# A change to a kernel

A Trainium2 kernel in raw Bass. Each change is traced through the code before it is run; then its result is given, and at the end why.

## The inputs

The reference program's inputs, by name, type and shape:

~~~text
x: float32 [4, 512, 320]
ctx_768: float32 [4, 512, 192]
L0_xattn_g1: float32 [320]
L0_xattn_be1: float32 [320]
L0_xattn_wq1: float32 [320, 1280]
L0_xattn_wk1: float32 [320, 1280]
L0_xattn_wv1: float32 [320, 1280]
L0_xattn_wo1: float32 [1280, 320]
L0_xattn_bo1: float32 [320]
L0_xattn_g2: float32 [320]
L0_xattn_be2: float32 [320]
L0_xattn_wq2: float32 [320, 1280]
L0_xattn_wk2: float32 [192, 1280]
L0_xattn_wv2: float32 [192, 1280]
L0_xattn_wo2: float32 [1280, 320]
L0_xattn_bo2: float32 [320]
L0_xattn_g3: float32 [320]
L0_xattn_be3: float32 [320]
L0_xattn_w_ff1: float32 [320, 2560]
L0_xattn_b_ff1: float32 [2560]
L0_xattn_w_ff2: float32 [1280, 320]
L0_xattn_b_ff2: float32 [320]
L1_xattn_n1_g: float32 [320]
L1_xattn_n1_b: float32 [320]
L1_xattn_q1: float32 [320, 320]
L1_xattn_k1: float32 [320, 320]
L1_xattn_v1: float32 [320, 320]
L1_xattn_o1_w: float32 [320, 320]
L1_xattn_o1_b: float32 [320]
L1_xattn_n2_g: float32 [320]
L1_xattn_n2_b: float32 [320]
L1_xattn_q2: float32 [320, 320]
L1_xattn_k2: float32 [192, 320]
L1_xattn_v2: float32 [192, 320]
L1_xattn_o2_w: float32 [320, 320]
L1_xattn_o2_b: float32 [320]
L1_xattn_n3_g: float32 [320]
L1_xattn_n3_b: float32 [320]
L1_xattn_ff_w1: float32 [320, 2560]
L1_xattn_ff_b1: float32 [2560]
L1_xattn_ff_w2: float32 [1280, 320]
L1_xattn_ff_b2: float32 [320]
L2_xattn_w_q: float32 [320, 320]
L2_xattn_w_k: float32 [320, 192]
L2_xattn_w_v: float32 [320, 192]
L2_xattn_w_k_dis: float32 [320, 192]
L2_xattn_w_v_dis: float32 [320, 192]
L2_xattn_w_gate: float32 [1, 192]
L2_xattn_b_gate: float32 [1]
L2_xattn_anat_gate_logit: float32 []
L2_xattn_dis_gate_logit: float32 []
L2_xattn_w_out: float32 [320, 320]
L2_xattn_b_out: float32 [320]
L3_xattn_Wq: float32 [320, 320]
L3_xattn_Wk: float32 [192, 320]
L3_xattn_Wv: float32 [192, 320]
L3_xattn_Wo: float32 [320, 320]
L3_xattn_bo: float32 [320]
~~~

## The kernel

This version passes the check below. Parts that the changes do not touch are left out, as marked.

~~~python
from contextlib import ExitStack
import concourse.bass as bass
from concourse import mybir
F32 = mybir.dt.float32
BF16 = mybir.dt.bfloat16
ALU = mybir.AluOpType
ACT = mybir.ActivationFunctionType
AX = mybir.AxisListType
P = 128
B = 4
N = 512
TB = N // P
D = 320
# ... lines 14 to 25 left out
class Memory:
    def __init__(self, nc, ctx):
        def sb(name, shape, dt=F32):
            return ctx.enter_context(nc.sbuf_tensor(name, shape, dt))
        self.x = sb("x_res", [P, B * TB, D])
        self.weights = sb("weights", [P, 10944])
        self.heads = sb("heads", [P, 10752])
        self.values = sb("values", [P, 5200])
        self.mixed = sb("mixed", [P, 10 * N])
        self.probs = sb("probs", [P, 2, TB, N])
# ... lines 36 to 40 left out
        self.sel = sb("sel", [P, P], BF16)
        self.mask = sb("mask", [P, 8])
        self.nmT = sb("nmT", [P, 2, N], BF16)
        self.ones = sb("ones", [P, 64])
        self.rec = sb("rec", [P, N])
        self.ox = sb("ox", [P, N])
        self.stats = sb("stats", [P, TB, 6])
        self.mv = sb("mv", [P, TB, 2])
        self.rstd = sb("rstd", [P, TB])
        self.vare = sb("vare", [P, TB])
# ... lines 51 to 54 left out
        self.bo_row = sb("bo_row", [P, D])
        self.ysum = sb("ysum", [P, 2, D])
        self.QUAD = ctx.enter_context(nc.psum_tensor("bank0", [P, 4, 512], F32))
        self.pair = [self.QUAD[:, 0:2, :], self.QUAD[:, 2:4, :], ctx.enter_context(nc.psum_tensor("bank4", [P, 2, 512], F32))]
        self.bank = [self.pair[i // 2][:, i % 2, :] for i in range(6)]
        self.bank += [ctx.enter_context(nc.psum_tensor(f"bank{i}", [P, 512], F32)) for i in (6, 7)]
# ... lines 61 to 70 stand in the diff
        self.XB = self.bank[6:8]
class Stage:
    def __init__(self, nc, ctx, name, index, like=None, **kw):
        self.name, self.index, self.nc, self.ctx = name, index, nc, ctx
# ... lines 75 to 77 left out
        self.prm = kw
        self.tag = name
        self.w_in = ctx.enter_context(nc.semaphore(f"{name}_w_in"))
    def sem(self, what):
        if what not in self.sems:
            self.sems[what] = self.ctx.enter_context(self.nc.semaphore(f"{self.name}_{what}"))
        return self.sems[what]
def program(nc, io):
    with ExitStack() as ctx:
        M = Memory(nc, ctx)
        stats, mv, vare, rstd, xn, xcopy = (ctx.enter_context(nc.semaphore(n)) for n in ("stats", "mv", "vare", "rstd", "xn", "xcopy"))
# ... lines 89 to 100 left out
        stages = [
# ... lines 102 to 117 left out
        def views(s):
# ... lines 119 to 126 left out
            if s.kind == "att" and p["big"]:
                nk = 2 if p["cross"] else 3
                w0 = 7040 if p["cross"] else 0
                v["wv"] = M.weights[:, w0:w0 + nk * 1280].rearrange("p (c f) -> p c f", c=nk)
                v["wo"] = M.weights[:, 3840:3840 + 10 * D].rearrange("p (c f) -> p c f", c=10)
                v["bo"] = M.weights[:, 9600:9920] if p["cross"] else M.bo_row[:, :]
                v["g"] = M.weights[:, 9920:9923] if p["cross"] else M.g_col[:, :]
# ... lines 134 to 147 stand in the diff
                v["OT"] = M.mixed[:, 0:1536].rearrange("p (c n) -> p c n", c=3)
                v["On"] = M.mixed[:, 1536:2816].rearrange("p (t f) -> p t f", t=TB)
                return v
            v["wq"] = M.weights[:, 0:1152].rearrange("p (c f) -> p c f", c=3)
            v["wk"] = M.weights[:, 1152:2304].rearrange("p (c f) -> p c f", c=3)
            v["wv"] = M.weights[:, 2304:3264].rearrange("p (c f) -> p c f", c=3)
# ... lines 154 to 170 left out
        V = {s.name: views(s) for s in stages}
# ... lines 172 to 175 left out
        def load_weights(sp, s):
# ... lines 177 to 184 left out
            def load_chunks(dst, src, chunks):
                full = len([1 for _, w in chunks if w == P])
# ... lines 187 to 202 left out
            if s.kind == "ff":
                load(M.b1_col[:, :], p["b1"])
                s.n_loads = n
                for k, (j0, j1) in enumerate(FF_BLOCKS):
                    for half in range(2):
                        f = slice(half * DFF + j0 * P, half * DFF + j1 * P)
                        sp.dma_start(v["w1"][:, 0:2, f], p["w1"][0:2 * P, f].rearrange("(c p) f -> p c f", p=P)).then_inc(s.sem(f"w1_{k}"), 16)
                        rows = slice(0, 64) if half else slice(64, P)
                        sp.dma_start(v["w1"][rows, 2, f], p["w1"][2 * P:D, f]).then_inc(s.sem(f"w1_{k}"), 16)
                sp.dma_start(v["wo"], p["wo"].rearrange("(c p) f -> p c f", p=P)).then_inc(s.sem("wo_in"), 16)
# ... lines 213 to 260 left out
        def norm_apply(t, batch):
            nc.vector.tensor_scalar(M.xn[:, t, 0:D], M.x[:, batch * TB + t, :], M.mv[:, t, 0:1], M.rstd[:, t:t + 1],
                                    ALU.subtract, ALU.mult)
            nc.vector.tensor_scalar(M.xn[:, t, D:D + 64], M.x[:, batch * TB + t, 2 * P:D], M.mv[:, t, 0:1], M.rstd[:, t:t + 1],
                                    ALU.subtract, ALU.mult).then_inc(xn, 1)
# ... lines 266 to 327 left out
        def kvT(s):
            return M.cT if s.prm["cross"] else M.hT
# ... lines 330 to 344 left out
                    last = nc.tensor.matmul(M.SM[t % 2][:, 0:D], v["OT"][0:w, c, t * P:t * P + P], v["wo"][0:w, c, :],
                                            start=c == 0, stop=c == nch - 1)
# ... lines 347 to 351 left out
                nc.scalar.copy(v["OT"][0:w, c, :], M.PJ[c % 2][0:w, :]).then_inc(s.sem("ot"), 1)
        def out_dve(dve, s, b):
            for t in range(TB):
                dve.wait_ge(s.sem("y"), after(b, TB, t + 1))
                nc.vector.tensor_tensor(M.ysum[:, t % 2, :], M.SM[t % 2][:, 0:D], M.bo_row[:, :], ALU.add).then_inc(s.sem("ysum"), 1)
# ... lines 357 to 359 left out
        class Turns:
            def __init__(self, name, stages, banks, steps):
# ... lines 362 to 367 left out
                for n in range(-1, self.N + 1):
                    for i in range(steps):
                        for item in self.step_items(n, i):
                            bank = len(self.place) % len(banks)
                            self.place[item] = (bank, count[bank])
                            count[bank] += 1
            def sem(self, what):
                if what not in self.sems:
                    self.sems[what] = ctx.enter_context(nc.semaphore(f"{self.name}_{what}"))
                return self.sems[what]
            def wait(self, eng, what, value):
                if value > 0:
                    eng.wait_ge(self.sem(what), value)
            def bank_of(self, item, n):
                return self.banks[self.place[item, n][0]]
            def wait_free(self, pe, item, n):
                bank, k = self.place[item, n]
                self.wait(pe, f"free{bank}", k)
            def wait_full(self, eng, item, n):
                if (item, n) in self.place:
                    bank, k = self.place[item, n]
                    eng.wait_ge(self.sem(f"full{bank}"), k + 1)
            def wait_out(self, eng, item, n):
                if (item, n) in self.place:
                    bank, k = self.place[item, n]
                    eng.wait_ge(self.sem(f"free{bank}"), k + 1)
            def full(self, item, n):
                return self.sem(f"full{self.place[item, n][0]}")
            def free(self, item, n):
                return self.sem(f"free{self.place[item, n][0]}")
        def n_view(r, n):
            return V[r.work[n][0].name]
        def loaded(eng, s):
            eng.wait_ge(s.w_in, 16 * s.n_loads)
# ... lines 402 to 468 stand in the diff
            nc.vector.tensor_reduce(v["negm"][:, U % 2, qb, :].rearrange("p (g k) -> p g k", g=2)[:, :, 0], M.ROWS[:, :, :], AX.X, ALU.max,
                                    negate=True).then_inc(r.sem("max"), 1)
        def w_negm_pe(pe, r, n, u):
            v, item = n_view(r, n), f"negm{u}"
            r.wait_free(pe, item, n)
            r.wait(pe, "max", 4 * (10 * n + u) + 4)
            for qb in range(TB):
                last = nc.tensor.transpose(r.bank_of(item, n)[:, qb * P:qb * P + P], v["negm"][:, (10 * n + u) % 2, qb, :], M.ident[:, :])
            last.then_inc(r.full(item, n), 1)
        def w_negm_act(act, r, n, u):
# ... lines 479 to 490 stand in the diff
            if U >= 2:
                r.wait_full(pool, f"den{(U - 2) % 10}", (U - 2) // 10)
            r.wait(pool, "exp", 4 * U + 2)
            nc.gpsimd.tensor_tensor(ps, pr[:, 0, :, :], pr[:, 1, :, :], ALU.add).then_inc(r.sem("part"), 1)
            for k in (2, 3):
# ... lines 496 to 522 stand in the diff
            r.wait(pe, "part", 3 * U + 3)
            for g in range(2):
                last = nc.tensor.matmul(r.bank_of(item, n)[64 * g:64 * g + 64, :], M.ones[:, :], v["psum"][:, U % 2, g, :], start=True, stop=True)
            last.then_inc(r.full(item, n), 1)
        def w_den_act(act, r, n, u):
            item = f"den{u}"
            r.wait(act, "rcp", 4 * (10 * n + u))
            r.wait_full(act, item, n)
            nc.scalar.copy(M.ox[:, :], r.bank_of(item, n)[:, :]).then_inc(r.free(item, n), 1)
        def w_recip_dve(dve, r, n, u, j):
            c = slice(j * P, j * P + P)
            if j == 0:
                r.wait_out(dve, f"den{u}", n)
                r.wait(dve, "on", 10 * n + u)
            nc.vector.reciprocal(M.rec[:, c], M.ox[:, c]).then_inc(r.sem("rcp"), 1)
# ... lines 538 to 545 stand in the diff
            s, v, U = r.work[n][0], n_view(r, n), 10 * n + u
            q, k, w, kT = r.bank_of(f"Q{u}", n), r.bank_of(f"K{u}", n), v["wqk"][U % 2], kvT(s)
            r.wait(pe, f"wqk{U % 2}", 16 * (U // 2 + 1))
            if u == 0:
                r.wait_out(pe, "T2", n)
                r.wait_out(pe, "C1", n)
            r.wait_free(pe, f"Q{u}", n)
            r.wait_free(pe, f"K{u}", n)
            nc.tensor.matmul(q[:, :], w[0:64, 2, :], M.hT[0:64, 2, :], start=True, stop=False)
            nc.tensor.matmul(k[:, :], w[64:P, 2, :], kT[64:P, last_chunk(s), :], start=True, stop=False)
        def w_QK_rest(pe, r, n, u):
            s, v, U = r.work[n][0], n_view(r, n), 10 * n + u
            q, k, w, kT, last_k = r.bank_of(f"Q{u}", n), r.bank_of(f"K{u}", n), v["wqk"][U % 2], kvT(s), last_chunk(s)
            for e in range(2):
                last = nc.tensor.matmul(q[:, :], w[:, e, :], M.hT[:, e, :], start=False, stop=e == 1)
            last.then_inc(r.full(f"Q{u}", n), 1)
            for e in range(last_k):
                last = nc.tensor.matmul(k[:, :], w[:, 3 + e, :], kT[:, e, :], start=False, stop=e == last_k - 1)
# ... lines 564 to 574 stand in the diff
            banks = [r.bank_of(f"V{j}_{t}", n) for j in range(2)]
            pe.wait_ge(s.sem("wv_in" + s.tag), 48)
            if t == 0:
                r.wait_out(pe, "T2", n)
                r.wait_out(pe, "C1", n)
            for j in range(2):
                r.wait_free(pe, f"V{j}_{t}", n)
            for j in range(2):
                strip = slice(64 * j, 64 * j + 64)
                nc.tensor.matmul(banks[j][:, :], kT[strip, c, tt], wv[strip, c, 512 * j:512 * j + 512], start=True, stop=False)
        def w_V_rest(pe, r, n, t):
            s, v = r.work[n][0], n_view(r, n)
            kT, tt, wv, c = kvT(s), slice(t * P, t * P + P), v["wv"], last_chunk(s)
            banks = [r.bank_of(f"V{j}_{t}", n) for j in range(2)]
            for j in range(2):
# ... lines 590 to 610 stand in the diff
            s, v, item = r.work[n][0], n_view(r, n), f"y{t}"
            r.wait_free(pe, item, n)
# ... lines 613 to 619 stand in the diff
            r.wait_full(dve, item, n)
            dve.wait_ge(s.sem("gb" + s.tag), 48)
            nc.vector.tensor_tensor(M.ysum[:, t % 2, :], r.bank_of(item, n)[:, 0:D], v["bo"], ALU.add).then_inc(r.free(item, n), 1)
            r.wait_out(dve, item, n)
            at = M.x[:, b * TB + t, :]
            nc.vector.tensor_tensor(at, M.ysum[:, t % 2, :], at, ALU.add).then_inc(x_done, 1)
        def w_T_pe(pe, r, n, c):
# ... lines 627 to 632 left out
            last.then_inc(r.full(item, n), 1)
        def w_T_act(act, r, n, c):
# ... lines 635 to 639 left out
            nc.scalar.activation(M.hT[:, c, :], r.bank_of(item, n)[:, :], ACT.Identity, bias=v["be"][:, c:c + 1],
                                 scale=v["g"][:, c:c + 1]).then_inc(r.free(item, n), 1)
        def w_C_pe(pe, r, n, c):
            item, a = f"C{c}", 128 * c
            r.wait_free(pe, item, n)
            if c == 0:
                r.wait(pe, "ctx_in", 32 * sum(r.cross[0:n + 1]))
            for t in range(TB):
                last = nc.tensor.transpose(r.bank_of(item, n)[:, t * P:t * P + P], M.ctx_in[:, t, a:a + P], M.ident[:, :])
            last.then_inc(r.full(item, n), 1)
        def w_C_act(act, r, n, c):
# ... lines 651 to 779 stand in the diff
                    w_sum_pool(pool, r, n, u)
                    if u == 3:
                        norm_pool(pool, n + 1)
        def wide_sync(sp, r):
            def pair_weights(U):
                n, u = U // 10, U % 10
                if U >= 2:
                    r.wait_full(sp, f"K{(U - 2) % 10}", (U - 2) // 10)
# ... lines 788 to 790 left out
            def columns(s):
# ... lines 792 to 794 left out
                sp.dma_start(v["bo"], p["bo"].rearrange("(a d) -> a d", a=1).broadcast_to([P, D])).then_inc(s.sem("gb" + s.tag), 16)
            def values(s):
                v, wv = V[s.name], s.prm["wv"]
                c = 1 if s.prm["cross"] else 2
                sp.dma_start(v["wv"][:, 0:c, :], wv[0:c * P, :].rearrange("(c p) f -> p c f", p=P)).then_inc(s.sem("wv_in" + s.tag), 16)
                sp.dma_start(v["wv"][0:64, c, :], wv[c * P:c * P + 64, :]).then_inc(s.sem("wv_in" + s.tag), 16)
                sp.dma_start(v["wv"][64:P, c, 512:1024], wv[c * P:c * P + 64, 512:1024]).then_inc(s.sem("wv_in" + s.tag), 16)
            def out(s):
                sp.dma_start(V[s.name]["wo"], s.prm["wo"].rearrange("(c p) f -> p c f", p=P)).then_inc(s.sem("wo_in" + s.tag), 16)
# ... lines 804 to 813 left out
            for U in range(2, 10 * r.N):
                n, u = U // 10, U % 10
                pair_weights(U)
                if u == 5 and n + 1 < r.N and r.cross[n + 1]:
                    r.wait_full(sp, "C1", n)
# ... lines 819 to 821 left out
                if U == 10 * B + 8:
                    r.wait_full(sp, "y3", B - 1)
# ... lines 824 to 826 left out
        class Run(Turns):
            def step_items(self, n, i):
                u, kb = i // 4, i % 4
                items = []
# ... lines 831 to 867 left out
        def cols_pe(pe, r, n, i):
# ... lines 869 to 871 left out
            for g in range(4):
                strip = slice(32 * g, 32 * g + 32)
                if g % 2 == 0:
                    r.wait(pe, "exp", 2 * (20 * n + i) - 1 + g // 2)
                last = nc.tensor.matmul(M.QUAD[:, g, :], v["KT"][strip, u, kb * P:kb * P + P], v["QT"][strip, u, :], start=True, stop=True)
            last.then_inc(r.sem("cols"), 1)
        def rows_pe4(pe, r, n, i, k):
# ... lines 879 to 888 left out
            for j in range(2):
                strip = slice(32 * (2 * half + j), 32 * (2 * half + j) + 32)
                last = nc.tensor.matmul(M.ROWS4[:, j, :], v["QB"][strip, u, qb * P:qb * P + P], v["KB"][strip, u, :], start=True, stop=True)
            last.then_inc(r.sem("rows"), 1)
        def rows_dve4(dve, r, n, i, k):
# ... lines 894 to 902 left out
            tile, at = (2, 16 - 16 * half) if u == 4 else (u % 2, 16 - 16 * (u % 2))
            nc.vector.tensor_reduce(v["negm"][:, tile, qb, 64 * half:64 * half + 64].rearrange("p (g k) -> p g k", g=2)[:, :, at], M.ROWS4[:, :, :],
                                    AX.X, ALU.max, negate=True).then_inc(r.sem("max"), 1)
        def exp_act4(act, r, n, i):
# ... lines 907 to 913 left out
            for h in range(2):
                nc.scalar.activation(v["probs"][g % slots][:, 2 * h:2 * h + 2, :], M.QUAD[:, 2 * h:2 * h + 2, :], ACT.Exp,
                                     scale=float(r.work[n][0].prm["dh"]) ** -0.5).then_inc(r.sem("exp"), 1)
# ... lines 917 to 921 left out
                last = nc.tensor.transpose(r.bank_of(item, n)[:, qb * P:qb * P + P], v["negm"][:, 2 if u == 4 else u % 2, qb, :], M.ident[:, :])
# ... lines 923 to 927 left out
            nc.vector.tensor_tensor(v["QT"][:, u, :], r.bank_of(item, n)[:, :], v["QT"][:, u, :], ALU.add).then_inc(r.free(item, n), 1)
# ... lines 929 to 939 left out
                    last = nc.tensor.matmul(r.bank_of(item, n)[32 * g:32 * g + 32, :], v["V"][n % 2][:, kb, 4 * u + g, :],
                                            v["probs"][(20 * n + 4 * u + kb) % slots][:, g, :], start=kb == 0, stop=kb == TB - 1)
# ... lines 942 to 954 left out
        def turn_dve4(dve, r, n, u):
            v, item = n_view(r, n), f"turn{u}"
            out = r.bank_of(item, n)[:, :].rearrange("p (t g d) -> p t g d", t=TB, g=4)
            rec = M.rec[:, 0:16].rearrange("p (t g) -> p t g", t=TB)
# ... lines 959 to 985 left out
                last = nc.tensor.matmul(r.bank_of(item, n)[:, 0:D], v["OT"][0:w, c, t * P:t * P + P], v["wo"][0:w, c, :], start=c == 0, stop=c == 2)
            last.then_inc(r.full(item, n), 1)
        def y_dve4(dve, r, n, t):
# ... lines 989 to 992 left out
            at = M.x[:, b * TB + t, :]
# ... lines 994 to 1043 left out
        def Q_act4(act, r, n, c):
# ... lines 1045 to 1048 left out
            for u, which in ((2 * c, 0), (2 * c + 1, 1)) if c < 2 else ((4, 2),):
                last = nc.scalar.activation(v["QT"][:, u, :], r.bank_of(item, n)[:, :], ACT.Identity, bias=M.mask[:, 6:7],
                                            scale=M.mask[:, which:which + 1])
# ... lines 1052 to 1088 left out
                last = nc.tensor.matmul(r.bank_of(item, n)[:, 0:D], kvT(s)[0:ew, e, t * P:t * P + P], v["wv"][0:ew, e, :],
                                        start=e == 0, stop=e == len(ch) - 1)
# ... lines 1091 to 1236 left out
        def narrow_dve(dve, r):
# ... lines 1238 to 1241 left out
                nc.vector.memset(n_view(r, 0)["V"][k][:, :, :, 16:32], 1.0).then_inc(r.sem("v_ones"), 1)
            nc.vector.memset(n_view(r, 0)["negm"][:, :, :, :], 0.0).then_inc(r.sem("negm_zero"), 1)
            r.wait(dve, "negm_zero", 1)
            for n in range(-1, r.N + 1):
                now, new, old = 0 <= n < r.N, n + 1 < r.N, 0 <= n - 1
                norm = ln and n + 2 <= r.N
                for i in range(20):
# ... lines 1249 to 1269 left out
                    if norm:
                        k, at = next_norm(r, n + 2)
# ... lines 1272 to 1311 left out
                sp.dma_start(V[s.name]["wo"][0:w, c, :], s.prm["wo"][a:a + w, :]).then_inc(s.sem("wo_in"), 16)
# ... lines 1313 to 1390 left out
                    nc.vector.scalar_tensor_tensor(out=v["OT"][:, j, :], in0=M.PJ[j % 2][:, :], scalar=M.b1_col[:, j:j + 1],
                                                   in1=v["gate"][:, j % 2, :], op0=ALU.add, op1=ALU.mult).then_inc(s.sem("ot"), 1)
# ... lines 1393 to 1448 left out
                        pe.wait_ge(s.sem("on"), after(b, TB, qb))
# ... lines 1450 to 1452 left out
                pe.wait_ge(s.sem("on"), after(b, TB, TB))
                out_pe(pe, s, b)
        def gated_act(act, s):
            v = V[s.name]
            for b in range(s.first, s.first + B):
# ... lines 1458 to 1464 left out
                def exponential(qb):
                    act.wait_ge(s.sem("sub"), after(b, 2 * TB, 2 * qb + 2))
                    nc.scalar.activation(G["S"][:, qb % 2, :, :], G["S"][:, qb % 2, :, :], ACT.Exp,
                                         scale=float(s.prm["dh"]) ** -0.5).then_inc(s.sem("e"), 1)
# ... lines 1469 to 1478 left out
        def gated_dve(dve, s):
# ... lines 1480 to 1492 left out
            for b in range(s.first, s.first + B):
                start(dve, s, b)
                dve.wait_ge(s.sem("in_evac" + s.tag), after(b - s.first, 5, 5))
                for e, (_, w) in enumerate(CCH):
                    for name, at in (("ctD", 0), ("ctA", NTOK)):
                        dst = G[name][0:w, e, :].rearrange("p (r k) -> p r k", r=4)[:, :, at:at + NTOK]
                        nc.vector.tensor_copy(dst, M.cT[0:w, e, at:at + NTOK].unsqueeze(1).broadcast_to([w, 4, NTOK])).then_inc(s.sem("tok"), 1)
# ... lines 1500 to 1505 left out
                nc.vector.tensor_scalar(gv[:, 1:2], gv[:, 0:1], 1.0 / NTOK, sc[:, 0:1], ALU.mult, ALU.add).then_inc(ch, 1)
# ... lines 1507 to 1510 left out
                for g in range(4):
                    q = slice(32 * g, 32 * g + 32)
                    nc.vector.tensor_copy(G["Vbd"][q, :, 16 * g:16 * g + 16],
                                          M.SM[1][q, 0:D].rearrange("p (c k) -> p c k", c=5)[:, :, 16 * g:16 * g + 16]).then_inc(s.sem("vbd"), 1)
# ... lines 1515 to 1518 left out
                for qb in range(TB):
# ... lines 1520 to 1528 left out
                        nc.vector.tensor_tensor(G["S"][:, qb % 2, g0:g0 + ng, :], src.rearrange("p (g k) -> p g k", k=NTOK),
                                                G["mx"][:, g0:g0 + ng].unsqueeze(2).broadcast_to([P, ng, NTOK]), ALU.subtract).then_inc(s.sem("sub"), 1)
# ... lines 1531 to 1536 left out
                    nc.vector.tensor_tensor(G["sum"][:, :].rearrange("p (h k) -> p h k", k=2), G["fac"][:, :].rearrange("p (h k) -> p h k", k=2),
                                            gv[:, 8:10].unsqueeze(1).broadcast_to([P, HEADS, 2]), ALU.mult).then_inc(ch, 1)
                    dve.wait_ge(ch, after(b, 3 + 3 * TB, 3 + 3 * qb + 3))
                    nc.vector.tensor_tensor(G["S"][:, qb % 2, :, :], G["S"][:, qb % 2, :, :], G["sum"][:, :].unsqueeze(2).broadcast_to([P, 40, NTOK]),
                                            ALU.mult).then_inc(s.sem("p"), 1)
                norm_next_dve(dve, s, b)
                out_dve(dve, s, b)
        def simple_sync(sp, s):
            load_weights(sp, s)
            if s.prm["cross"]:
# ... lines 1547 to 1553 stand in the diff
            sp.dma_start(M.x[:, 0:TB, :], io["x"][0:N, :].rearrange("(t p) d -> p t d", p=P)).then_inc(x_first, 16)
            for s in stages:
                if s.index in runs:
                    (wide_sync if s.index == 0 else narrow_sync)(sp, runs[s.index])
                elif s.kind != "att":
                    simple_sync(sp, s)
            sp.wait_ge(x_done, X_IN + len(stages) * NX)
# ... lines 1561 to 1563 left out
        def _(pool):
# ... lines 1565 to 1567 left out
            nc.gpsimd.memset(M.nmT[:, :, :], 0.0).then_inc(consts0, 1)
            nc.gpsimd.memset(M.sel[:, :], 0.0).then_inc(consts0, 1)
            pool.wait_ge(consts0, 3)
            nc.gpsimd.affine_select(out=M.ident[:, :], in_=M.ident[:, :], compare_op=ALU.not_equal, fill=1.0, base=0,
                                    pattern=[[-1, P]], channel_multiplier=1).then_inc(consts, 1)
            pool.wait_ge(consts, 1)
            for k, row in enumerate((0, 64)):
                quadrant = slice(32 * (row // 32), 32 * (row // 32) + 32)
                nc.gpsimd.affine_select(out=M.sel[quadrant, :], in_=M.sel[quadrant, :], compare_op=ALU.not_equal, fill=1.0,
                                        base=-(row % 32), pattern=[[0, P]], channel_multiplier=1).then_inc(consts, 1)
                pool.wait_ge(consts, k + 2)
            norm_pool(pool, 0)
            for s in stages:
                if s.index * B == LN_BATCHES:
                    hold(pool, xn, TB * (LN_BATCHES + 1))
                    start(pool, s, s.first)
                    copy_pool(0)
                if s.index in runs:
                    (wide_pool if s.index == 0 else narrow_pool)(pool, runs[s.index])
# ... lines 1587 to 1700 left out
~~~

## The check

Each version is built for the chip and then run in the instruction-level simulator with its race detector on. The run must end, and the outputs must be finite and agree with the reference within bounds. A version can fail by a data race, a semaphore race, a deadlock, NaN or inf, wrong values, a read of memory that it has not written, or a refusal by the build. The simulator fills memory that was never written with NaN and refuses most reads of bytes that still belong to an earlier tile.

## Change 1, to the kernel above

~~~diff
--- before.py
+++ after.py
@@ -61,10 +61,8 @@
         self.PJ = self.bank[0:2]
         self.SM = self.bank[2:4]
         self.ST = self.bank[4:6]
-        self.ROWS = self.pair[1]
-        self.COLS = self.pair[0]
-        self.WOB = self.pair[2][:, 0, :]
-        self.WX = [self.pair[2][:, 1, :]] + self.bank[6:8]
+        self.COLS = self.pair[0:2]
+        self.ROWS = self.pair[2]
         self.OB = self.bank[6]
         self.TR = self.bank[7]
         self.ROWS4 = self.pair[2]
@@ -134,14 +132,14 @@
                 v["be"] = M.weights[:, 9923:9926] if p["cross"] else M.b_col[:, :]
                 v["probs"] = M.probs[:, :, :, :].rearrange("p a (b g) n -> p (a b) g n", g=2)
                 v["psum"] = M.heads[:, 0:2048].rearrange("p (s g n) -> p s g n", s=2, g=2)
-                v["QT"] = M.heads[:, 2048:3584].rearrange("p (s n) -> p s n", s=3)
-                v["KT"] = M.heads[:, 3584:5120].rearrange("p (s n) -> p s n", s=3)
+                v["QT"] = M.heads[:, 2048:3072].rearrange("p (s n) -> p s n", s=2)
+                v["KT"] = M.heads[:, 3072:4096].rearrange("p (s n) -> p s n", s=2)
                 v["QB"] = M.heads[:, 5120:5632].bitcast(BF16).rearrange("p (s n) -> p s n", s=2)
                 v["KB"] = M.heads[:, 5632:6144].bitcast(BF16).rearrange("p (s n) -> p s n", s=2)
                 v["wqk"] = [M.heads[:, a:a + (2 + nk) * P].rearrange("p (c f) -> p c f", f=P) for a in (6144, 6784)]
                 v["negm"] = M.heads[:, 7424:8448].rearrange("p (s q k) -> p s q k", s=2, q=TB)
                 v["V"] = M.values[:, 0:5120].rearrange("p (t h d) -> p t h d", t=TB, h=HEADS)
-                v["OT"] = [M.mixed[:, c * N:c * N + N] for c in range(10)] + [M.heads[:, 8448 + c * N:8448 + c * N + N] for c in range(3)]
+                v["OT"] = [M.mixed[:, c * N:c * N + N] for c in range(10)] + [M.heads[:, a:a + N] for a in (4096, 4608, 8448, 8960, 9472)]
                 return v
             if s.kind == "gated":
                 v["wo"] = M.weights[:, 3 * 1280:3 * 1280 + 3 * D].rearrange("p (c f) -> p c f", c=3)
@@ -402,67 +400,61 @@
         def x_ready(eng, s, b):
             eng.wait_ge(x_done, X_IN + (s.index * B + b) * TB - (B - 1) * TB)
         PAIRS = HEADS // 2
-        WLEAD = 5
+        SLOTS = 15
         class WideRun(Turns):
-            def step_items(self, n, i):
-                u, kb = i // 4, i % 4
+            def step_items(self, n, u):
                 items = []
                 now, new, old = 0 <= n < self.N, n + 1 < self.N, 0 <= n - 1
-                if kb == 3 and (new if u == 9 else now):
-                    items += [(f"negm{(u + 1) % 10}", n + 1 if u == 9 else n)]
-                if kb == 0 and (now if u < 8 else new):
+                if now if u < 8 else new:
                     w, m = ((u + 2) % 10, n if u < 8 else n + 1)
                     items += [(f"Q{w}", m), (f"K{w}", m)]
-                if i in (33, 35, 37, 39) and new:
-                    items += [("V0_%d" % ((i - 33) // 2), n + 1), ("V1_%d" % ((i - 33) // 2), n + 1)]
-                if i in (17, 21, 23, 25) and now:
-                    items += [("V2_%d" % (17, 21, 23, 25).index(i), n)]
-                if i in (7, 9, 11, 13) and old:
-                    items += [("y%d" % ((i - 7) // 2), n - 1)]
-                if i == 29 and new:
+                if u in (1, 2, 3, 4) and old:
+                    items += [(f"y{u - 1}", n - 1)]
+                if u in (5, 6) and now:
+                    items += [(f"V2_{2 * u - 10}", n), (f"V2_{2 * u - 9}", n)]
+                if u == 7 and new:
                     items += [("T0", n + 1), ("T1", n + 1)]
-                if i == 30 and new:
-                    items += [("T2", n + 1)] + ([("C0", n + 1)] if self.cross[n + 1] else [])
-                if i == 31 and new and self.cross[n + 1]:
-                    items += [("C1", n + 1)]
-                if kb == 2 and (old if u == 0 else now):
-                    items += [(f"den{(u - 1) % 10}", n - 1 if u == 0 else n)]
+                if u in (8, 9) and new:
+                    items += [(f"V0_{2 * u - 16}", n + 1), (f"V1_{2 * u - 16}", n + 1)]
+                if new if u == 9 else now:
+                    items += [(f"negm{(u + 1) % 10}", n + 1 if u == 9 else n)]
+                if u == 7 and new:
+                    items += [("T2", n + 1)] + ([("C0", n + 1), ("C1", n + 1)] if self.cross[n + 1] else [])
+                if u in (8, 9) and new:
+                    items += [(f"V0_{2 * u - 15}", n + 1), (f"V1_{2 * u - 15}", n + 1)]
+                if now:
+                    items += [(f"mix{u}", n), (f"den{u}", n)]
                 return items
-        def w_scores(pe, r, n, i):
-            v, u, kb, U = n_view(r, n), i // 4, i % 4, 10 * n + i // 4
-            r.wait(pe, "exp", 40 * n + i)
+        def w_scores(pe, r, n, u, kb):
+            v, U = n_view(r, n), 10 * n + u
+            cols = M.COLS[kb % 2]
+            r.wait(pe, "exp", 4 * U + kb - 1)
             for g in range(2):
                 strip = slice(64 * g, 64 * g + 64)
-                nc.tensor.matmul(M.COLS[:, g, :], v["KT"][strip, U % 3, kb * P:kb * P + P], v["QT"][strip, U % 3, :], start=True, stop=False)
+                nc.tensor.matmul(cols[:, g, :], v["KT"][strip, U % 2, kb * P:kb * P + P], v["QT"][strip, U % 2, :], start=True, stop=False)
+        def w_subtract(pe, r, n, u, kb):
+            v, U = n_view(r, n), 10 * n + u
             if kb == 0:
                 r.wait_out(pe, f"negm{u}", n)
             for g in range(2):
                 strip = slice(64 * g, 64 * g + 64)
-                last = nc.tensor.matmul(M.COLS[:, g, :], M.sel[strip, :], M.nmT[strip, U % 2, :], start=False, stop=True)
+                last = nc.tensor.matmul(M.COLS[kb % 2][:, g, :], M.sel[strip, :], M.nmT[strip, U % 2, :], start=False, stop=True)
             last.then_inc(r.sem("cols"), 1)
-        def w_ahead(r, n, i):
-            n, i = n + (i + WLEAD) // 40, (i + WLEAD) % 40
-            return (n, i // 4, i % 4) if 0 <= n < r.N else None
-        def w_rows_pe(pe, r, n, i):
-            at = w_ahead(r, n, i)
-            if at is None:
+        def w_rows_pe(pe, r, U, qb):
+            if not 0 <= U < 10 * r.N:
                 return
-            n, u, qb = at
-            v, U = n_view(r, n), 10 * n + u
+            v = n_view(r, U // 10)
             if qb == 0:
-                r.wait_out(pe, f"Q{u}", n)
-                r.wait_out(pe, f"K{u}", n)
+                r.wait(pe, "cast", 2 * U + 2)
             r.wait(pe, "max", 4 * U + qb)
             for g in range(2):
                 strip = slice(64 * g, 64 * g + 64)
                 last = nc.tensor.matmul(M.ROWS[:, g, :], v["QB"][strip, U % 2, qb * P:qb * P + P], v["KB"][strip, U % 2, :], start=True, stop=True)
             last.then_inc(r.sem("rows"), 1)
-        def w_rows_dve(dve, r, n, i):
-            at = w_ahead(r, n, i)
-            if at is None:
+        def w_rows_dve(dve, r, U, qb):
+            if not 0 <= U < 10 * r.N:
                 return
-            n, u, qb = at
-            v, U = n_view(r, n), 10 * n + u
+            v = n_view(r, U // 10)
             if qb == 0 and U >= 2:
                 r.wait_full(dve, f"negm{(U - 2) % 10}", (U - 2) // 10)
             r.wait(dve, "rows", 4 * U + qb + 1)
@@ -479,12 +471,13 @@
             item = f"negm{u}"
             r.wait_full(act, item, n)
             nc.scalar.copy(M.nmT[:, (10 * n + u) % 2, :], r.bank_of(item, n)[:, :]).then_inc(r.free(item, n), 1)
-        def w_exp_act(act, r, n, i):
-            v, kb, U = n_view(r, n), i % 4, 10 * n + i // 4
-            r.wait(act, "mix", 40 * n + i - 3)
+        def w_exp_act(act, r, n, u, kb):
+            v, U = n_view(r, n), 10 * n + u
+            if U:
+                r.wait_full(act, f"mix{(U - 1) % 10}", (U - 1) // 10)
             r.wait(act, "part", 3 * (U - 1) + (1, 1, 2, 3)[kb])
-            r.wait(act, "cols", 40 * n + i + 1)
-            nc.scalar.activation(v["probs"][:, kb, :, :], M.COLS[:, :, :], ACT.Exp, scale=float(r.work[n][0].prm["dh"]) ** -0.5).then_inc(r.sem("exp"), 1)
+            r.wait(act, "cols", 4 * U + kb + 1)
+            nc.scalar.activation(v["probs"][:, kb, :, :], M.COLS[kb % 2][:, :, :], ACT.Exp, scale=float(r.work[n][0].prm["dh"]) ** -0.5).then_inc(r.sem("exp"), 1)
         def w_sum_pool(pool, r, n, u):
             v, U = n_view(r, n), 10 * n + u
             pr, ps = v["probs"], v["psum"][:, U % 2, :, :]
@@ -496,27 +489,25 @@
                 r.wait(pool, "part", 3 * U + k - 1)
                 r.wait(pool, "exp", 4 * U + k + 1)
                 nc.gpsimd.tensor_tensor(ps, ps, pr[:, k, :, :], ALU.add).then_inc(r.sem("part"), 1)
-        def w_mix_pe(pe, r, n, i):
-            n, i = n + (i - 1) // 40, (i - 1) % 40
-            if not 0 <= n < r.N:
-                return
-            v, u, kb, U = n_view(r, n), i // 4, i % 4, 10 * n + i // 4
-            if u == 0:
-                r.wait_out(pe, f"V1_{kb}", n)
-            if u == 8:
-                r.wait_out(pe, f"V2_{kb}", n)
-            if kb == 0:
-                r.wait(pe, "ob", U)
-            r.wait(pe, "exp", 40 * n + i + 1)
-            for g in range(2):
-                last = nc.tensor.matmul(M.WOB[64 * g:64 * g + 64, :], v["V"][:, kb, 2 * u + g, :], v["probs"][:, kb, g, :], start=kb == 0, stop=kb == TB - 1)
-            last.then_inc(r.sem("mix"), 1)
+        def w_mix_pe(pe, r, n, u):
+            v, item, U = n_view(r, n), f"mix{u}", 10 * n + u
+            bank = r.bank_of(item, n)
+            r.wait_free(pe, item, n)
+            for kb in range(TB):
+                if u == 0:
+                    r.wait_out(pe, f"V1_{kb}", n)
+                if u == 8:
+                    r.wait_out(pe, f"V2_{kb}", n)
+                r.wait(pe, "exp", 4 * U + kb + 1)
+                for g in range(2):
+                    last = nc.tensor.matmul(bank[64 * g:64 * g + 64, :], v["V"][:, kb, 2 * u + g, :], v["probs"][:, kb, g, :], start=kb == 0, stop=kb == TB - 1)
+            last.then_inc(r.full(item, n), 1)
         def w_mix_act(act, r, n, u):
-            v, U = n_view(r, n), 10 * n + u
-            if U >= 13:
-                r.wait_full(act, "y3", (U - 13) // 10)
-            r.wait(act, "mix", 4 * U + 4)
-            nc.scalar.copy(v["OT"][U % 13], M.WOB[:, :]).then_inc(r.sem("ob"), 1)
+            v, item, U = n_view(r, n), f"mix{u}", 10 * n + u
+            if U >= SLOTS:
+                r.wait_full(act, "y3", (U - SLOTS) // 10)
+            r.wait_full(act, item, n)
+            nc.scalar.copy(v["OT"][U % SLOTS], r.bank_of(item, n)[:, :]).then_inc(r.free(item, n), 1)
         def w_den_pe(pe, r, n, u):
             v, item, U = n_view(r, n), f"den{u}", 10 * n + u
             r.wait_free(pe, item, n)
@@ -538,8 +529,8 @@
         def w_divide_dve(dve, r, n, u):
             v, U = n_view(r, n), 10 * n + u
             r.wait(dve, "rcp", 4 * U + 4)
-            r.wait(dve, "ob", U + 1)
-            nc.vector.tensor_tensor(v["OT"][U % 13], v["OT"][U % 13], M.rec[:, :], ALU.mult).then_inc(r.sem("on"), 1)
+            r.wait_out(dve, f"mix{u}", n)
+            nc.vector.tensor_tensor(v["OT"][U % SLOTS], v["OT"][U % SLOTS], M.rec[:, :], ALU.mult).then_inc(r.sem("on"), 1)
         def last_chunk(s):
             return 1 if s.prm["cross"] else 2
         def w_QK_first(pe, r, n, u):
@@ -564,11 +555,12 @@
             last.then_inc(r.full(f"K{u}", n), 1)
         def w_QK_act(act, r, n, u, which):
             v, item, U = n_view(r, n), f"{which}{u}", 10 * n + u
+            r.wait(act, "cols", 4 * (U - 1))
+            r.wait(act, "rows", 4 * (U - 1))
             r.wait_full(act, item, n)
-            r.wait(act, "cols", 4 * (U - 2))
-            r.wait(act, "rows", 4 * (U - 1))
-            nc.scalar.copy(v[which + "T"][:, U % 3, :], r.bank_of(item, n)[:, :])
-            nc.scalar.copy(v[which + "B"][:, U % 2, :], r.bank_of(item, n)[:, :]).then_inc(r.free(item, n), 1)
+            nc.scalar.copy(v[which + "T"][:, U % 2, :], r.bank_of(item, n)[:, :]).then_inc(r.free(item, n), 1)
+            r.wait_out(act, item, n)
+            nc.scalar.copy(v[which + "B"][:, U % 2, :], v[which + "T"][:, U % 2, :]).then_inc(r.sem("cast"), 1)
         def w_V_first(pe, r, n, t):
             s, v = r.work[n][0], n_view(r, n)
             kT, tt, wv, c = kvT(s), slice(t * P, t * P + P), v["wv"], last_chunk(s)
@@ -590,21 +582,20 @@
                 for e in range(c):
                     last = nc.tensor.matmul(banks[j][:, :], kT[:, e, tt], wv[:, e, 512 * j:512 * j + 512], start=False, stop=e == c - 1)
                 last.then_inc(r.full(f"V{j}_{t}", n), 1)
-        def w_V2_first(pe, r, n, t):
+        def w_V2_pe(pe, r, n, t):
             s, v, item = r.work[n][0], n_view(r, n), f"V2_{t}"
             kT, tt, wv, c = kvT(s), slice(t * P, t * P + P), v["wv"], last_chunk(s)
             r.wait_free(pe, item, n)
-            nc.tensor.matmul(r.bank_of(item, n)[:, 0:256], kT[0:64, c, tt], wv[0:64, c, 1024:1280], start=True, stop=False)
-        def w_V2_rest(pe, r, n, t):
-            s, v, item = r.work[n][0], n_view(r, n), f"V2_{t}"
-            kT, tt, wv, c = kvT(s), slice(t * P, t * P + P), v["wv"], last_chunk(s)
-            for e in range(c):
-                last = nc.tensor.matmul(r.bank_of(item, n)[:, 0:256], kT[:, e, tt], wv[:, e, 1024:1280], start=False, stop=e == c - 1)
+            if t == 0:
+                r.wait(pe, "wv_zero", 2)
+            for e in range(c + 1):
+                last = nc.tensor.matmul(r.bank_of(item, n)[:, 0:256], kT[:, e, tt], wv[:, e, 1024:1280], start=e == 0, stop=e == c)
             last.then_inc(r.full(item, n), 1)
         def w_V_act(act, r, n, t, j):
             v, item = n_view(r, n), f"V{j}_{t}"
             nh = 4 if j == 2 else 8
-            r.wait(act, "mix", 40 * n if j == 2 else 40 * (n - 1) + 32)
+            if t == 0:
+                r.wait_full(act, "mix9" if j == 2 else "mix7", n - 1)
             r.wait_full(act, item, n)
             nc.scalar.copy(v["V"][:, t, 8 * j:8 * j + nh, :], r.bank_of(item, n)[:, 0:nh * 64].rearrange("p (h d) -> p h d", h=nh)).then_inc(r.free(item, n), 1)
         def w_y_pe(pe, r, n, t):
@@ -613,7 +604,7 @@
             r.wait(pe, "on", 10 * (n + 1))
             pe.wait_ge(s.sem("wo_in" + s.tag), 16)
             for c in range(10):
-                last = nc.tensor.matmul(r.bank_of(item, n)[:, 0:D], v["OT"][(10 * n + c) % 13][:, t * P:t * P + P], v["wo"][:, c, :], start=c == 0, stop=c == 9)
+                last = nc.tensor.matmul(r.bank_of(item, n)[:, 0:D], v["OT"][(10 * n + c) % SLOTS][:, t * P:t * P + P], v["wo"][:, c, :], start=c == 0, stop=c == 9)
             last.then_inc(r.full(item, n), 1)
         def w_y_dve(dve, r, n, t):
             (s, b), v, item = r.work[n], n_view(r, n), f"y{t}"
@@ -651,129 +642,126 @@
             item = f"C{c}"
             r.wait_full(act, item, n)
             nc.scalar.copy(M.cT[:, c, :], r.bank_of(item, n)[:, :]).then_inc(r.free(item, n), 1)
+        def w_V_pe(pe, r, n, t):
+            w_V_first(pe, r, n, t)
+            w_V_rest(pe, r, n, t)
         def wide_pe(pe, r):
             for n in range(-1, r.N + 1):
                 now, new, old = 0 <= n < r.N, n + 1 < r.N, 0 <= n - 1
-                for i in range(40):
-                    u, kb = i // 4, i % 4
+                for u in range(10):
+                    U, m, w = 10 * n + u, n if u < 8 else n + 1, (u + 2) % 10
+                    qk = now if u < 8 else new
+                    w_rows_pe(pe, r, U + 1, 0)
                     if now:
-                        w_scores(pe, r, n, i)
-                    w_rows_pe(pe, r, n, i)
-                    if kb == 3 and u < 9 and now:
-                        w_negm_pe(pe, r, n, u + 1)
-                    if kb == 3 and u == 9 and new:
-                        w_negm_pe(pe, r, n + 1, 0)
-                    if kb == 0 and u < 8 and now:
-                        w_QK_first(pe, r, n, u + 2)
-                    if kb == 0 and u >= 8 and new:
-                        w_QK_first(pe, r, n + 1, u - 8)
-                    if i in (33, 35, 37, 39) and new:
-                        w_V_first(pe, r, n + 1, (i - 33) // 2)
-                    if i in (17, 21, 23, 25) and now:
-                        w_V2_first(pe, r, n, (17, 21, 23, 25).index(i))
-                    w_mix_pe(pe, r, n, i)
-                    if kb == 0 and u < 8 and now:
-                        w_QK_rest(pe, r, n, u + 2)
-                    if kb == 0 and u >= 8 and new:
-                        w_QK_rest(pe, r, n + 1, u - 8)
-                    if i in (33, 35, 37, 39) and new:
-                        w_V_rest(pe, r, n + 1, (i - 33) // 2)
-                    if i in (17, 21, 23, 25) and now:
-                        w_V2_rest(pe, r, n, (17, 21, 23, 25).index(i))
-                    if i in (7, 9, 11, 13) and old:
-                        w_y_pe(pe, r, n - 1, (i - 7) // 2)
-                    if i == 29 and new:
+                        w_scores(pe, r, n, u, 0)
+                        w_subtract(pe, r, n, u, 0)
+                        w_scores(pe, r, n, u, 1)
+                    w_rows_pe(pe, r, U + 1, 1)
+                    if now:
+                        w_subtract(pe, r, n, u, 1)
+                        w_scores(pe, r, n, u, 2)
+                        w_subtract(pe, r, n, u, 2)
+                    w_rows_pe(pe, r, U + 1, 2)
+                    if now:
+                        w_scores(pe, r, n, u, 3)
+                        w_subtract(pe, r, n, u, 3)
+                    if qk:
+                        w_QK_first(pe, r, m, w)
+                    w_rows_pe(pe, r, U + 1, 3)
+                    if qk:
+                        w_QK_rest(pe, r, m, w)
+                    if u in (1, 2, 3, 4) and old:
+                        w_y_pe(pe, r, n - 1, u - 1)
+                    if u in (5, 6) and now:
+                        w_V2_pe(pe, r, n, 2 * u - 10)
+                        w_V2_pe(pe, r, n, 2 * u - 9)
+                    if u == 7 and new:
                         w_T_pe(pe, r, n + 1, 0)
                         w_T_pe(pe, r, n + 1, 1)
-                    if i == 30 and new:
+                    if u in (8, 9) and new:
+                        w_V_pe(pe, r, n + 1, 2 * u - 16)
+                    if u < 9 and now:
+                        w_negm_pe(pe, r, n, u + 1)
+                    if u == 9 and new:
+                        w_negm_pe(pe, r, n + 1, 0)
+                    if u == 7 and new:
                         w_T_pe(pe, r, n + 1, 2)
                         if r.cross[n + 1]:
                             w_C_pe(pe, r, n + 1, 0)
-                    if i == 31 and new and r.cross[n + 1]:
-                        w_C_pe(pe, r, n + 1, 1)
-                    if kb == 2 and u == 0 and old:
-                        w_den_pe(pe, r, n - 1, 9)
-                    if kb == 2 and u and now:
-                        w_den_pe(pe, r, n, u - 1)
+                            w_C_pe(pe, r, n + 1, 1)
+                    if u in (8, 9) and new:
+                        w_V_pe(pe, r, n + 1, 2 * u - 15)
+                    if now:
+                        w_mix_pe(pe, r, n, u)
+                        w_den_pe(pe, r, n, u)
         def wide_act(act, r):
             for n in range(-1, r.N + 1):
-                now, new, old = 0 <= n < r.N, n + 1 < r.N, 0 <= n - 1
-                for i in range(40):
-                    u, kb = i // 4, i % 4
+                now, new = 0 <= n < r.N, n + 1 < r.N
+                for u in range(10):
+                    m, w = n if u < 8 else n + 1, (u + 2) % 10
                     if now:
-                        w_exp_act(act, r, n, i)
-                    if kb == 3 and u < 9 and now:
-                        w_negm_act(act, r, n, u + 1)
-                    if kb == 3 and u == 9 and new:
-                        w_negm_act(act, r, n + 1, 0)
-                    if i == 0 and old:
-                        w_mix_act(act, r, n - 1, 9)
-                    if kb == 0 and u and now:
-                        w_mix_act(act, r, n, u - 1)
-                    if kb == 0 and u < 8 and now:
-                        w_QK_act(act, r, n, u + 2, "Q")
-                        w_QK_act(act, r, n, u + 2, "K")
-                    if kb == 0 and u >= 8 and new:
-                        w_QK_act(act, r, n + 1, u - 8, "Q")
-                        w_QK_act(act, r, n + 1, u - 8, "K")
-                    if i in (33, 35, 37, 39) and new:
-                        w_V_act(act, r, n + 1, (i - 33) // 2, 0)
-                        w_V_act(act, r, n + 1, (i - 33) // 2, 1)
-                    if i in (17, 21, 23, 25) and now:
-                        w_V_act(act, r, n, (17, 21, 23, 25).index(i), 2)
-                    if i == 29 and new:
+                        for kb in range(TB):
+                            w_exp_act(act, r, n, u, kb)
+                    if now if u < 8 else new:
+                        w_QK_act(act, r, m, w, "Q")
+                        w_QK_act(act, r, m, w, "K")
+                    if u in (5, 6) and now:
+                        w_V_act(act, r, n, 2 * u - 10, 2)
+                        w_V_act(act, r, n, 2 * u - 9, 2)
+                    if u == 7 and new:
                         w_T_act(act, r, n + 1, 0)
                         w_T_act(act, r, n + 1, 1)
-                    if i == 30 and new:
+                    if u in (8, 9) and new:
+                        w_V_act(act, r, n + 1, 2 * u - 16, 0)
+                        w_V_act(act, r, n + 1, 2 * u - 16, 1)
+                    if u < 9 and now:
+                        w_negm_act(act, r, n, u + 1)
+                    if u == 9 and new:
+                        w_negm_act(act, r, n + 1, 0)
+                    if u == 7 and new:
                         w_T_act(act, r, n + 1, 2)
                         if r.cross[n + 1]:
                             w_C_act(act, r, n + 1, 0)
-                    if i == 31 and new and r.cross[n + 1]:
-                        w_C_act(act, r, n + 1, 1)
-                    if kb == 2 and u == 0 and old:
-                        w_den_act(act, r, n - 1, 9)
-                    if kb == 2 and u and now:
-                        w_den_act(act, r, n, u - 1)
+                            w_C_act(act, r, n + 1, 1)
+                    if u in (8, 9) and new:
+                        w_V_act(act, r, n + 1, 2 * u - 15, 0)
+                        w_V_act(act, r, n + 1, 2 * u - 15, 1)
+                    if now:
+                        w_mix_act(act, r, n, u)
+                        w_den_act(act, r, n, u)
         def wide_dve(dve, r):
             nc.vector.memset(n_view(r, 0)["negm"][:, :, :, :], 0.0).then_inc(r.sem("negm_zero"), 1)
             r.wait(dve, "negm_zero", 1)
+            for s in (r.work[0][0], r.work[B][0]):
+                nc.vector.memset(V[s.name]["wv"][64:P, last_chunk(s), 1024:1280], 0.0).then_inc(r.sem("wv_zero"), 1)
             for n in range(-1, r.N + 1):
-                now, new, old = 0 <= n < r.N, n + 1 < r.N, 0 <= n - 1
-                for i in range(40):
-                    u, kb = i // 4, i % 4
-                    w_rows_dve(dve, r, n, i)
-                    if kb == 3 and u == 0 and old:
-                        w_recip_dve(dve, r, n - 1, 9, 0)
-                        w_recip_dve(dve, r, n - 1, 9, 1)
-                    if kb == 3 and u and now:
-                        w_recip_dve(dve, r, n, u - 1, 0)
-                        w_recip_dve(dve, r, n, u - 1, 1)
-                    if kb in (0, 1) and (n + (u - 2) // 10) in range(r.N) and (now or u < 2):
-                        w, m = (u - 2) % 10, n + (u - 2) // 10
-                        if kb == 0:
-                            w_recip_dve(dve, r, m, w, 2)
-                            w_recip_dve(dve, r, m, w, 3)
-                        else:
-                            w_divide_dve(dve, r, m, w)
-                    if i in (7, 9, 11, 13) and old:
-                        w_y_dve(dve, r, n - 1, (i - 7) // 2)
+                now, old = 0 <= n < r.N, 0 <= n - 1
+                for u in range(10):
+                    U = 10 * n + u
+                    for qb in range(TB):
+                        w_rows_dve(dve, r, U + 1, qb)
+                    if 0 <= U - 1 < 10 * r.N:
+                        for j in range(4):
+                            w_recip_dve(dve, r, (U - 1) // 10, (U - 1) % 10, j)
+                        w_divide_dve(dve, r, (U - 1) // 10, (U - 1) % 10)
+                    if u in (1, 2, 3, 4) and old:
+                        w_y_dve(dve, r, n - 1, u - 1)
                     if now:
                         k, at = n + 1, (n + 1) % B
-                        if i == 6:
+                        if u == 2:
                             dve.wait_ge(x_done, X_IN + max(0, (k - B + 1) * TB))
-                        if i in (6, 8, 10, 12):
-                            t = (6, 8, 10, 12).index(i)
-                            nc.vector.bn_stats(M.stats[:, t, :], M.x[:, at * TB + t, :]).then_inc(stats, 1)
-                        if i == 14:
+                            for t in range(TB):
+                                nc.vector.bn_stats(M.stats[:, t, :], M.x[:, at * TB + t, :]).then_inc(stats, 1)
+                        if u == 3:
                             dve.wait_ge(stats, after(k, TB, TB))
                             for t in range(TB):
                                 nc.vector.bn_aggr(M.mv[:, t, :], M.stats[:, t, :]).then_inc(mv, 1)
-                        if i in (18, 20, 22, 24):
-                            t = (18, 20, 22, 24).index(i)
-                            if t == 0:
+                        if u in (5, 6):
+                            if u == 5:
                                 dve.wait_ge(rstd, after(k, 1, 1))
                                 r.wait_full(dve, "T2", n)
-                            norm_apply(t, at)
+                            for t in (2 * u - 10, 2 * u - 9):
+                                norm_apply(t, at)
         def wide_pool(pool, r):
             for n in range(r.N):
                 for u in range(PAIRS):
@@ -1547,7 +1535,7 @@
                 for b in range(s.first, s.first + B):
                     start(sp, s, b)
                     load_context(sp, s, b)
-        runs = {0: WideRun("r0", stages[0:2], M.WX, 40), 3: Run("r3", stages[3:5], M.XB, 20), 7: Run("r7", stages[7:8], M.XB, 20)}
+        runs = {0: WideRun("r0", stages[0:2], M.XB, 10), 3: Run("r3", stages[3:5], M.XB, 20), 7: Run("r7", stages[7:8], M.XB, 20)}
         block = ctx.enter_context(nc.Block())
         @block.sync
         def _(sp):
~~~

### Trace

**1. Hunks, in order.**
- PSUM map: `COLS = self.pair[0:2]` (banks 0-1 and 2-3), `ROWS = pair[2]` (4-5). `WOB` and `WX` go.
- `QT`/`KT` shrink to two slots; `OT` has 15 slots, adding heads 4096 and 4608.
- `step_items` counts by u; `w_scores` splits off `w_subtract`; `w_ahead` goes.
- `w_exp_act` and `w_mix_*`: semaphores "mix" and "ob" give way to item `mix{u}` in the turn banks.
- `w_divide_dve`, `w_y_pe`: new waits and slot modulus.
- `w_QK_act`: the bf16 copy reads SBUF; new semaphore "cast".
- `w_V2_pe`: full-height last chunk, semaphore "wv_zero".
- `w_V_act` waits on mix items. The PE, ACT and DVE loops are rewritten. The run takes `M.XB` and 10 steps.

**2. Space.** QT 2048-3072, KT 3072-4096, new OT slots 4096-4608 and 4608-5120, QB from 5120. The old slots 8448, 8960 and 9472 end at 9984 of 10752; negm ends at 8448. Nothing overlaps.

**3. Does the turn order match on every engine?** For n=3, u=7, `step_items` gives Q9, K9, T0, T1, negm8, T2, (C0, C1), mix7, den7. `wide_pe` issues exactly these, and `wide_act` evacuates in this order. At u=8: Q0, K0 of n+1, V0_0, V1_0, negm9, V0_1, V1_1, mix8, den8; both loops agree. At u=1: Q3, K3, y0, negm2, mix1, den1, where y0 is freed by DVE. At n=-1, u=7 gives T0, T1, T2; u=8 gives Q0, K0, V; u=9 also gives negm0. At n=8 only y0..y3 remain. Q/K and V0/V1 are consecutive items, so they lie in different banks. The counts serialize: item k on a bank needs k frees, and each free needs its full.

**4. COLS.** `w_scores` waits `4 * U + kb - 1`. For U=1, kb=0 that is exp 3, so exp(0,2), the last reader of COLS[0], is finished. For kb=1 it is 4, so exp(0,3) is finished. Subtract uses the same strip and bank as the scores whose group it closes, and `kb % 2` puts the scores issued in between into other banks. Exp reads only the pair whose `cols` count has arrived. No bank is used by two engines at once here.

**5. Do two Q/K slots suffice?** Scores U=5 use slot 1. Q7 also writes slot 1, after `r.wait(act, "cols", 4 * (U - 1))` = 24, which is all of pairs 0..5. `rows` 24 covers QB and KB of pair 5. ACT does this in step 5 after the exps; PE issued those scores before QK_first of that step. The waits are reachable and sufficient.

**6. Is the bf16 copy ordered behind the fp32 copy?** The first copy increments free; `r.wait_out(act, item, n)` waits for k+1, and only this copy can supply increment k+1. Then QB is written and "cast" rises. Rows U wait for `2 * U + 2`: U=0 needs 2 (Q0, K0), U=79 needs 160. The first scores of U come after its rows on PE, so cast also covers QT and KT.

**7. Rows and negm.** Rows for U+1 run in step U. The first are at n=-1, u=9 (U+1=0), where cast 2 comes from ACT at u=8. Each qb waits `max` 4U+qb, so one ROWS pair is enough. DVE's `negm` slot waits for the transpose of U-2. `nmT[(U+1)%2]` is written after negm(U+1) is full; PE finishes matmuls in program order, so subtract of U-1 is past. Subtract of U waits for negm U's free at kb 0.

**8. Probs, mix, V.** Exp(U, kb) waits for mix(U-1) full and for part 3(U-1)+(1,1,2,3), so both readers of that probs slot are finished. Mix waits exp 4U+kb+1. V heads 0-15 of the next n are written at u=8,9 after mix7 is full; mix8 and mix9 read heads 16-19. V2 of n at u=5 waits for mix9 of n-1. Only t=0 waits, but t=0 comes first in ACT's order for each j. Mix u=0 waits V1_kb, mix u=8 waits V2_kb. V0_kb has its own bank and no wait there, but its ACT copy precedes that of V1_kb on a queue the Trainium skill's PSUM page calls strict FIFO, and its bank must already be free before later items such as mix itself or its predecessor can take it. That closes it.

**9. OT.** Slot U%15: U=15 reuses slot 0 of pair 0. `wait_full(act, "y3", (U - SLOTS) // 10)` means y3 of n=0, issued at n=1, u=4; mix_act 15 is at n=1, u=5, so it is reachable. U=24 replaces pair 9 and waits for the same y3; U=25 waits for y3 of n=1, issued at step 24. The divide waits rcp 4U+4 and mix's free.

**10. Den and reciprocal.** den_act(U) waits rcp 4U, delivered by DVE in step U after rows U+1, which PE issues earlier in that step. recip(U-1) waits den(U-1)'s free, from step U-1, and `on` U-1. At n=8, u=0 DVE handles U-1=79. y0 then waits on=80. No cycle appears. In step 3, DVE waits for y2, which PE issues before mix3; the pool sums before norm_pool, and exp(4) is not needed by DVE for bn_aggr. rstd waits at u=5.

**11. V2 at full height: are rows 64-127 defined?** The left side `kT[:, e, tt]`, chunk c, rows 64-127, is already read by K's `kT[64:P, last_chunk(s), :]`; `norm_apply` writes the duplicate columns D:D+64. The right side is `wv[64:P, c, 1024:1280]`, which no DMA fills: `values` writes rows 64:P only at 512:1024. The memset zeroes exactly that block for `r.work[0][0]` and `r.work[B][0]`. The wv regions 0-3840 and 7040-9600 are disjoint, and wo at 3840-7040 touches neither. PE waits `wv_zero` 2 before t=0. Later trips keep the zeros. The product there is finite times 0.

**12. hT reuse.** T0 of n+1 is transposed after Q9, K9 and V2 of n on PE, so T_act's wait_full covers their reads. Q0 of n+1 waits T2's and C1's free. The other waits inside `w_T_act` and `w_T_pe` are left out.

**13. Row tiles.** QK_first's 64-row matmuls precede 128-row ones in the same banks, sometimes with nothing between. The Trainium skill's PSUM page limits its collision finding to different row tiles of one tiling mode; here a full-array matmul, needing all rows including the strip in use, follows in program order.

**14. LN moves.** stats at u=2 wait x_done for k=n+1. For n=7 that is 20 beyond X_IN, that is batches through n=4, added in n=5. norm_apply still waits rstd and T2 of n.

**15. Forecast.** No fault was met. The riskiest new access is V2's read of wv rows 64-127, closed by the `wv_zero` memset and `r.wait(pe, "wv_zero", 2)`. What remains is the omitted lines, which might still use "mix" or "ob"; nothing printed shows that. The forecast is a pass.

Verdict before the run: it passes the check (chance of passing: 82 in 100).

### Result

The version passed the check. It also gave the right result on a Trainium2 chip.

## Why change 1 passed

A near version failed with a data race:

~~~text
RaceCondition: Serialization hazard (Pool instruction with Q7 core 0 writing SBUF partitions 64-79 then Pool instruction with Q7 core 4 writing SBUF partitions 64-79): the earlier instruction is Pool instruction #15 and engine Pool is only synchronized with Pool instructions through #13 when the current instruction issues; two Q7 cores both reading, or both writing, the same 16 SBUF partitions at the same time can corrupt data and hang the Pool engine (seen on trn2 hardware). Make the Pool engine wait for the earlier instruction's completion before it issues the current one.
Earlier instruction:
[cut]
~~~

From that version to this one:

~~~diff
--- before.py
+++ after.py
@@ -733,4 +733,6 @@
             nc.vector.memset(n_view(r, 0)["negm"][:, :, :, :], 0.0).then_inc(r.sem("negm_zero"), 1)
             r.wait(dve, "negm_zero", 1)
+            for s in (r.work[0][0], r.work[B][0]):
+                nc.vector.memset(V[s.name]["wv"][64:P, last_chunk(s), 1024:1280], 0.0).then_inc(r.sem("wv_zero"), 1)
             for n in range(-1, r.N + 1):
                 now, old = 0 <= n < r.N, 0 <= n - 1
@@ -1563,7 +1565,4 @@
                                         base=-(row % 32), pattern=[[0, P]], channel_multiplier=1).then_inc(consts, 1)
                 pool.wait_ge(consts, k + 2)
-            for s in stages[0:2]:
-                c = 1 if s.prm["cross"] else 2
-                nc.gpsimd.memset(V[s.name]["wv"][64:P, c, 1024:1280], 0.0).then_inc(runs[0].sem("wv_zero"), 1)
             norm_pool(pool, 0)
             for s in stages:
~~~

The riskiest addition is the full-height read in `w_V2_pe`. It takes `wv[:, e, 1024:1280]` for the last chunk, where `values` fills rows 64:P only at `512:1024`. Columns 0:512 of those rows stay unwritten too, but no matmul shown reads them; the new zeros cover exactly the unwritten block that this read takes, and `r.wait(pe, "wv_zero", 2)` holds the first such matmul until both memsets are done.

The engine that writes the zeros matters too. The near version put `nc.gpsimd.memset(V[s.name]["wv"][64:P, c, 1024:1280], 0.0)` on Pool, straight before `norm_pool(pool, 0)`, with no Pool wait between. Counted from an operand start of 64, core 0 writes 64-79; counted from start 0, core 4 does. The message gives Pool #15 as the earlier instruction, with Pool synchronized only through #13. #15 is likely the second memset, and the later instruction likely comes from `norm_pool`, whose lines are left out.

The GPSIMD page supports its basis, since consecutive Pool instructions are no barrier between cores. In this version `nc.vector.memset` in `wide_dve` does the work, and the last Pool instruction before `norm_pool` is an `affine_select` awaited by `pool.wait_ge(consts, k + 2)`.

The trace in hindsight. The forecast was right. Step 11 decided it: it checked which rows no DMA fills, the exact memset block, and the wait for 2. It did not ask why the zeros are written by Vector rather than Pool, which is the hazard that the near version shows.

Step 13 is false at "sometimes with nothing between": in one bank something always stands between. For Q it is at least K's first matmul, for K the two `w_QK_rest` matmuls on Q.

Step 4 speaks of scores issued between a pair's scores and the subtract that closes them. `wide_pe` issues none there: only `w_rows_pe(pe, r, U + 1, 1)` stands between, at kb 1, and it writes `M.ROWS`.

Step 13's remark that a full-array matmul needs the strip in use rested on a guess. Step 12 left `w_T_act` and `w_T_pe` unseen, and step 15 doubted left-out lines still using "mix" or "ob"; the pass settles those doubts for the checked run.

To carry over. When padding rows are zeroed so that a matmul can read full height, check the exact block and the reader's wait. If Pool does the zeroing from a start partition other than 0, check also that Pool waits or explicitly drains before its next instruction covering those partitions from another start.
